# A change to a kernel

A Trainium2 kernel in Tile for eight cores. Each change is traced through the code before it is run; then its result is given, and at the end why.

## The inputs

From the reference program:

~~~python
kernel_name = 'mk_xattn_ffn_d1_seqx_r8_5ba744'
~~~

The reference program's inputs, by name, type and shape, before any split over the cores:

~~~text
x: bfloat16 [16, 256, 128]
ctx_768: bfloat16 [16, 1601, 96]
L0_xattn_Wq: bfloat16 [128, 1024]
L0_xattn_Wk: bfloat16 [96, 1024]
L0_xattn_Wv: bfloat16 [96, 1024]
L0_xattn_Wo: bfloat16 [1024, 128]
L0_xattn_bo: bfloat16 [128]
L0_ffn_router_weight: bfloat16 [32, 128]
L0_ffn_router_bias: bfloat16 [32]
L0_ffn_gate_w: bfloat16 [32, 64, 128]
L0_ffn_up_w: bfloat16 [32, 64, 128]
L0_ffn_down_w: bfloat16 [32, 128, 64]
L0_ffn_shared_gate_w: bfloat16 [128, 128]
L0_ffn_shared_up_w: bfloat16 [128, 128]
L0_ffn_shared_down_w: bfloat16 [128, 128]
~~~

## The kernel

This version passes the check below.

~~~python
from contextlib import ExitStack
from concourse import bass, mybir
from concourse.bass import MemoryType
from concourse.kernels.custom_comms.mesh import tile_mesh_allgather_device
F32 = mybir.dt.float32
F16 = mybir.dt.float16
BF16 = mybir.dt.bfloat16
ALU = mybir.AluOpType
ACTF = mybir.ActivationFunctionType
ENG = mybir.EngineType
PSUM = MemoryType.PSUM
NK = 1601
NT = 13
TAIL = NK - 12 * 128
def input_shard_spec():
    s = ("core_a", "core_b", "hbm")
    return {"x": (s, None, None), "ctx_768": (s, None, None)}
class Background:
    def __init__(self):
        self.step = 0
        self.queue = []
        self.pe = self.dve = 0
        self.forced = False
    def add(self, name, gen, due):
        at = next((k for k, i in enumerate(self.queue) if i[3] > due), len(self.queue))
        self.queue.insert(at, [name, gen, self.step, due])
    def run_one(self, item):
        try:
            pe, dve, wait = next(item[1])
            item[2] = self.step + wait
            self.pe -= pe
            self.dve -= dve
        except StopIteration:
            self.queue.remove(item)
    def fill(self, pe, dve):
        self.pe = min(self.pe + pe, pe)
        self.dve = min(self.dve + dve, dve)
        while self.pe > 0 and self.dve > 0:
            item = next((i for i in self.queue if i[2] <= self.step), None)
            if item is None:
                return
            self.run_one(item)
    def finish(self, name=None):
        while self.queue and (name is None or any(i[0] == name for i in self.queue)):
            self.forced = True
            self.run_one(self.queue[0])
            self.forced = False
def kernel(tc, ins, outs):
    nc = tc.nc
    out = outs[0]
    x_d, ctx_d = ins["x"], ins["ctx_768"]
    with ExitStack() as es:
        cp = es.enter_context(tc.tile_pool(name="const", bufs=1))
        wp = es.enter_context(tc.tile_pool(name="work", bufs=3))
        kp = es.enter_context(tc.tile_pool(name="kt", bufs=3))
        pp = es.enter_context(tc.tile_pool(name="pt", bufs=4))
        dp = es.enter_context(tc.tile_pool(name="dr", bufs=1, space=MemoryType.DRAM))
        ps_s = es.enter_context(tc.tile_pool(name="ps_s", bufs=3, space=PSUM))
        ps_a = es.enter_context(tc.tile_pool(name="ps_a", bufs=2, space=PSUM))
        ps_m = es.enter_context(tc.tile_pool(name="ps_m", bufs=3, space=PSUM))
        es.enter_context(tc.manual_schedule(engines={ENG.PE, ENG.Activation, ENG.DVE, ENG.Pool}))
        vcopy, acopy = nc.vector.tensor_copy, nc.scalar.copy
        def mm_tile(shape, dt=F32):
            return ps_m.tile(shape, dt, tag="mm", name="mm")
        x_sb = cp.tile([128, 4, 128], BF16, name="x_sb")
        ctx_sb = cp.tile([128, 2, NT, 96], BF16, name="ctx_sb")
        wq_sb = cp.tile([128, 1024], BF16, name="wq_sb")
        wk_sb = cp.tile([96, 1024], BF16, name="wk_sb")
        wv_sb = cp.tile([96, 1024], BF16, name="wv_sb")
        wo_sb = cp.tile([128, 8, 128], BF16, name="wo_sb")
        bo_sb = cp.tile([128, 128], BF16, name="bo_sb")
        rb_sb = cp.tile([128, 32], BF16, name="rb_sb")
        rw_sb = cp.tile([32, 128], BF16, name="rw_sb")
        g_sb = cp.tile([128, 17, 128], BF16, name="g_sb")
        u_sb = cp.tile([128, 17, 128], BF16, name="u_sb")
        d_sb = cp.tile([128, 17, 128], BF16, name="d_sb")
        ld = nc.sync.dma_start
        xv = x_d[:, :, :].rearrange("b (p j) h -> p b (j h)", p=128)
        xs = x_sb[:].rearrange("p (b j) h -> p b (j h)", b=2)
        cv = [ctx_d[b, 0:1536, :].rearrange("(p j) c -> p j c", p=128) for b in range(2)]
        ld(out=xs[:, 0, :], in_=xv[:, 0, :])
        ld(out=wq_sb[:, 0:512], in_=ins["L0_xattn_Wq"][:, 0:512])
        ld(out=wk_sb[:, 0:512], in_=ins["L0_xattn_Wk"][:, 0:512])
        ld(out=ctx_sb[:, 0, 0:6, :], in_=cv[0][:, 0:6, :])
        ld(out=wv_sb[:], in_=ins["L0_xattn_Wv"][:, :])
        ld(out=ctx_sb[:, 0, 6:12, :], in_=cv[0][:, 6:12, :])
        ld(out=ctx_sb[0:TAIL, 0, 12, :], in_=ctx_d[0, 1536:NK, :])
        ld(out=wq_sb[:, 512:1024], in_=ins["L0_xattn_Wq"][:, 512:1024])
        ld(out=wk_sb[:, 512:1024], in_=ins["L0_xattn_Wk"][:, 512:1024])
        ld(out=xs[:, 1, :], in_=xv[:, 1, :])
        ld(out=ctx_sb[:, 1, 0:12, :], in_=cv[1])
        ld(out=ctx_sb[0:TAIL, 1, 12, :], in_=ctx_d[1, 1536:NK, :])
        ld(out=rw_sb[:], in_=ins["L0_ffn_router_weight"][:, :])
        ld(out=bo_sb[:], in_=ins["L0_xattn_bo"][:].partition_broadcast(128))
        ld(out=rb_sb[:], in_=ins["L0_ffn_router_bias"][:].partition_broadcast(128))
        ld(out=wo_sb[:], in_=ins["L0_xattn_Wo"][:, :].rearrange("(c p) d -> p c d", p=128))
        ld(out=g_sb[:, 0:16, :], in_=ins["L0_ffn_gate_w"][:, :, :].rearrange("(c k) i h -> (k i) c h", k=2))
        ld(out=u_sb[:, 0:16, :], in_=ins["L0_ffn_up_w"][:, :, :].rearrange("(c k) i h -> (k i) c h", k=2))
        ld(out=d_sb[:, 0:16, :].rearrange("p c (k i) -> p (c k) i", k=2),
           in_=ins["L0_ffn_down_w"][:, :, :].rearrange("e h i -> h e i"))
        ld(out=g_sb[:, 16, :], in_=ins["L0_ffn_shared_gate_w"][:, :])
        ld(out=u_sb[:, 16, :], in_=ins["L0_ffn_shared_up_w"][:, :])
        ld(out=d_sb[:, 16, :], in_=ins["L0_ffn_shared_down_w"][:, :])
        idb = cp.tile([128, 128], BF16, name="idb")
        idh = cp.tile([128, 128], F16, name="idh")
        idf = cp.tile([128, 128], F32, name="idf")
        warm = cp.tile([128, 512], BF16, name="warm")
        nc.vector.memset(warm[:], 0.0)
        nc.gpsimd.memset(idf[:], 0.0)
        nc.gpsimd.affine_select(out=idf[:], in_=idf[:], compare_op=ALU.not_equal, fill=1.0, base=0,
                                pattern=[[-1, 128]], channel_multiplier=1)
        nhalf = cp.tile([128, 4], F32, name="nhalf")
        nc.gpsimd.memset(nhalf[:], -0.5)
        vcopy(out=idb[:], in_=idf[:])
        vcopy(out=idh[:], in_=idf[:])
        wt = mm_tile([128, 512])
        for _ in range(7):
            nc.tensor.matmul(wt[:], warm[:, 0:128], warm[:], start=True, stop=True)
        def ln_stats(src, mv, t):
            st = wp.tile([128, 6], F32, name="st", tag="st")
            nc.vector.bn_stats(out=st[:], in_=src)
            nc.vector.bn_aggr(out=mv[:, t, :], in_=st[:])
        def ln_rstd(mv, rs, t0, t1):
            nc.vector.tensor_scalar(out=rs[:, t0:t1], in0=mv[:, t0:t1, 1], scalar1=1e-5, scalar2=None, op0=ALU.add)
            nc.gpsimd.tensor_tensor(out=rs[:, t0:t1], in0=rs[:, t0:t1], in1=nhalf[:, t0:t1], op=ALU.pow)
        def ln_apply(dst, src, mv, rs, t):
            nc.vector.tensor_scalar(out=dst, in0=src, scalar1=mv[:, t, 0:1], scalar2=rs[:, t:t + 1],
                                    op0=ALU.subtract, op1=ALU.mult)
        xn = cp.tile([128, 4, 128], F16, name="xn")
        xnT = cp.tile([128, 512], F16, name="xnT")
        mva = cp.tile([128, 4, 2], F32, name="mva")
        rsa = cp.tile([128, 4], F32, name="rsa")
        def ln1_stats(b):
            for t in (2 * b, 2 * b + 1):
                ln_stats(x_sb[:, t, :], mva, t)
            ln_rstd(mva, rsa, 2 * b, 2 * b + 2)
        def ln1_apply(b):
            for t in (2 * b, 2 * b + 1):
                ln_apply(xn[:, t, :], x_sb[:, t, :], mva, rsa, t)
        def ln1_tr(b, eng):
            pt = mm_tile([128, 256], F16)
            for i in range(2):
                nc.tensor.transpose(pt[:, i * 128:(i + 1) * 128], xn[:, 2 * b + i, :], idh[:])
            eng(out=xnT[:, b * 256:(b + 1) * 256], in_=pt[:])
        ctxT = cp.tile([96, 2, NK], BF16, name="ctxT")
        def ctx_transpose(b, j0, j1, eng):
            pt = mm_tile([96, 1024], BF16)
            for j in range(j0, j1):
                n = 128 if j < 12 else TAIL
                nc.tensor.transpose(pt[:, (j - j0) * 128:(j - j0) * 128 + n], ctx_sb[0:n, b, j, :],
                                    idb[0:n, 0:n])
            n = min(NK, j1 * 128) - j0 * 128
            eng(out=ctxT[:, b, j0 * 128:j0 * 128 + n], in_=pt[:, 0:n])
        wqT = cp.tile([128, 8, 128], BF16, name="wqT")
        wkT = cp.tile([128, 8, 96], BF16, name="wkT")
        Am = cp.tile([128, 16, 96], F16, name="Am")
        QP = cp.tile([96, 2, 16, 256], F16, name="QP")
        def a_tr(p0, p1, e1, e2):
            n = p1 - p0
            t1 = mm_tile([128, 4, 128], BF16)
            for p in range(p0, p1):
                nc.tensor.transpose(t1[:, p - p0, :], wq_sb[:, p * 128:(p + 1) * 128], idb[:])
            e1(out=wqT[:, p0:p1, :], in_=t1[:, 0:n, :])
            t2 = mm_tile([128, 4, 96], BF16)
            for p in range(p0, p1):
                nc.tensor.transpose(t2[:, p - p0, :], wk_sb[:, p * 128:(p + 1) * 128], idb[0:96, 0:96])
            e2(out=wkT[:, p0:p1, :], in_=t2[:, 0:n, :])
        def a_mm(p0, p1, e1, e2):
            n = p1 - p0
            ms = [mm_tile([128, 4, 96]) for _ in range(2)]
            for p in range(p0, p1):
                for sd in range(2):
                    o = sd * 64
                    nc.tensor.matmul(ms[sd][:, p - p0, :], wqT[o:o + 64, p, :], wkT[o:o + 64, p, :],
                                     start=True, stop=True)
            av = Am[:].rearrange("c (p s) d -> c p s d", s=2)
            for sd, e in enumerate((e1, e2)):
                e(out=av[:, p0:p1, sd, :], in_=ms[sd][:, 0:n, :])
        def q_proj(b, p, eng=None):
            m = mm_tile([96, 2, 256])
            for i in range(2):
                nc.tensor.matmul(m[:, i, :], Am[:, 2 * p + i, :], xnT[:, b * 256:(b + 1) * 256], start=True, stop=True)
            (eng or vcopy)(out=QP[:, b, 2 * p:2 * p + 2, :], in_=m[:])
        VT = {}
        def v_alloc(b, p):
            if b == 0:
                VT[b, p] = kp.tile([128, NT, 2, 65], F16, name="vt", tag="vt")
            else:
                VT[b, p] = cp.tile([128, NT, 2, 65], F16, name="vt1_%d" % p)
            nc.gpsimd.memset(VT[b, p][:, :, :, 64:65], 1.0)
        def v_proj(b, p, c, eng=None):
            v = VT[b, p]
            j0, j1 = 4 * c, min(4 * c + 4, NT)
            n = 128 if c < 3 else TAIL
            m = mm_tile([128, 4, 2, 64])
            for j in range(j0, j1):
                nc.tensor.matmul(m[0:n, j - j0, :, :], ctxT[:, b, j * 128:j * 128 + n],
                                 wv_sb[:, p * 128:(p + 1) * 128], start=True, stop=True)
            (eng or vcopy)(out=v[0:n, j0:j1, :, 0:64], in_=m[0:n, 0:j1 - j0, :, :])
        ln1_stats(0)
        a_tr(0, 1, acopy, acopy)
        a_mm(0, 1, acopy, acopy)
        ln1_apply(0)
        ln1_tr(0, vcopy)
        ctx_transpose(0, 0, 4, acopy)
        q_proj(0, 0, vcopy)
        sel = cp.tile([32, 2048], F16, name="sel")
        tiny = cp.tile([128, 32], F32, name="tiny")
        gs_t = [cp.tile([128, 8], F32, name="gs%d" % t) for t in range(4)]
        def late_consts():
            nc.gpsimd.memset(sel[:], 1.0)
            nc.gpsimd.affine_select(out=sel[:], in_=sel[:], compare_op=ALU.is_ge, fill=0.0, base=0,
                                    pattern=[[1, 2048]], channel_multiplier=-64)
            nc.gpsimd.affine_select(out=sel[:], in_=sel[:], compare_op=ALU.is_ge, fill=0.0, base=63,
                                    pattern=[[-1, 2048]], channel_multiplier=64)
            nc.gpsimd.iota(tiny[:], pattern=[[-1, 32]], base=0, channel_multiplier=0,
                           allow_small_or_imprecise_dtypes=True)
            nc.gpsimd.tensor_scalar(out=tiny[:], in0=tiny[:], scalar1=1e-20, scalar2=0.0, op0=ALU.mult, op1=ALU.add)
            for t in range(4):
                nc.gpsimd.memset(gs_t[t][:], -3e38)
        gT = cp.tile([128, 17, 128], BF16, name="gT")
        uT = cp.tile([128, 17, 128], BF16, name="uT")
        dT = cp.tile([128, 17, 128], BF16, name="dT")
        rwT = cp.tile([128, 32], F32, name="rwT")
        xb = cp.tile([128, 4, 128], F32, name="xb")
        rbf = cp.tile([128, 32], F32, name="rbf")
        def w_tr(src, dst, c0, c1):
            pt = mm_tile([128, 4, 128], BF16)
            for c in range(c0, c1):
                nc.tensor.transpose(pt[:, c - c0, :], src[:, c, :], idb[:])
            vcopy(out=dst[:, c0:c1, :], in_=pt[:, 0:c1 - c0, :])
        def small_prep():
            pt = mm_tile([128, 32], BF16)
            nc.tensor.transpose(pt[:], rw_sb[:], idb[0:32, 0:32])
            vcopy(out=rwT[:], in_=pt[:])
            for t in range(4):
                nc.gpsimd.tensor_tensor(out=xb[:, t, :], in0=x_sb[:, t, :], in1=bo_sb[:], op=ALU.add)
            nc.gpsimd.tensor_copy(out=rbf[:], in_=rb_sb[:])
        bg = Background()
        def g_q(b, p, eng=None):
            q_proj(b, p, eng)
            yield 262, 598, 0
        def g_v(b, p):
            v_alloc(b, p)
            for c in range(4):
                v_proj(b, p, c)
                yield (264, 598, 0) if c < 3 else (66, 200, 0)
        def g_start():
            v_alloc(0, 0)
            v_proj(0, 0, 0)
            yield 264, 598, 0
            ctx_transpose(0, 4, 8, vcopy)
            yield 264, 600, 0
            v_proj(0, 0, 1)
            yield 264, 598, 0
            ctx_transpose(0, 8, 13, vcopy)
            yield 330, 700, 0
            v_proj(0, 0, 2)
            yield 264, 598, 0
            v_proj(0, 0, 3)
            yield 66, 200, 0
        def g_a(p0, p1):
            a_tr(p0, p1, vcopy, vcopy)
            yield 100 * (p1 - p0), 800, 1
            a_mm(p0, p1, vcopy, vcopy)
            yield 100 * (p1 - p0), 800, 0
        def g_b1():
            ln1_stats(1)
            yield 0, 700, 3
            ln1_apply(1)
            yield 0, 400, 1
            ln1_tr(1, vcopy)
            yield 131, 330, 0
            for j0, j1 in ((0, 4), (4, 8), (8, 12), (12, 13)):
                ctx_transpose(1, j0, j1, vcopy)
                yield 264, 598, 0
        def g_w():
            late_consts()
            small_prep()
            yield 66, 200, 0
            for s, d in ((g_sb, gT), (u_sb, uT), (d_sb, dT)):
                for c0 in range(0, 17, 4):
                    w_tr(s, d, c0, min(17, c0 + 4))
                    yield 264, 598, 0
        OT = [cp.tile([128, 8, 128], F16, name="oT%d" % t) for t in range(4)]
        RL = cp.tile([128, 64], F32, name="RL")
        fin_a = cp.tile([128, 3, 128], BF16, name="fin_a")
        fin_b = cp.tile([128, 128], BF16, name="fin_b")
        rl_used = [0]
        class Unit:
            def __init__(self, b, tiles, p):
                self.b, self.tiles, self.p = b, tiles, p
                self.nq = len(tiles)
                self.w = 128 * self.nq
                self.per = 2 // self.nq
                self.q0 = (tiles[0] % 2) * 128
                self.steps = [list(range(j, min(j + self.per, 12))) for j in range(0, 12, self.per)] + [[12]]
                self.acc = None
                self.sims, self.pts = {}, {}
            def rows(self, i):
                return 128 if self.steps[i][0] < 12 else TAIL
            def sim(self, i):
                if i == 0:
                    bg.finish("q%d_%d" % (self.b, self.p))
                s = ps_s.tile([128, self.per, 2, self.w], F32, name="s", tag="s")
                n = self.rows(i)
                for k, j in enumerate(self.steps[i]):
                    nc.tensor.matmul(s[0:n, k, :, :], ctxT[:, self.b, j * 128:j * 128 + n],
                                     QP[:, self.b, 2 * self.p:2 * self.p + 2, self.q0:self.q0 + self.w],
                                     start=True, stop=True)
                self.sims[i] = s
            def exp(self, i):
                n, nj = self.rows(i), len(self.steps[i])
                pt = pp.tile([128, self.per, 2, self.w], BF16, name="pt", tag="pt")
                nc.scalar.activation(out=pt[0:n, 0:nj, :, :], in_=self.sims.pop(i)[0:n, 0:nj, :, :], func=ACTF.Exp,
                                     scale=0.125)
                self.pts[i] = pt
            def av(self, i):
                if self.acc is None:
                    if (self.b, self.p) != (0, 0):
                        bg.finish("v%d_%d" % (self.b, self.p))
                    self.acc = ps_a.tile([128, 4, 128], F32, name="acc", tag="acc")
                n, pt = self.rows(i), self.pts.pop(i)
                for k, j in enumerate(self.steps[i]):
                    for h in range(2):
                        for t in range(self.nq):
                            nc.tensor.matmul(self.acc[:, h * self.nq + t, 0:65], pt[0:n, k, h, t * 128:t * 128 + 128],
                                             VT[self.b, self.p][0:n, j, h, :],
                                             start=(j == 0 and h == 0 and t == 0), stop=(j == 12),
                                             skip_group_check=True)
                if i == len(self.steps) - 1:
                    self.norm()
            def norm(self):
                nq, ns = self.nq, 2 * self.nq
                rl = RL[:, rl_used[0]:rl_used[0] + ns]
                rl_used[0] += ns
                nc.vector.reciprocal(out=rl, in_=self.acc[:, 0:ns, 64])
                on = wp.tile([128, 2, 2, 64], F16, name="on", tag="on")
                nc.vector.tensor_tensor(
                    out=on[:, 0:nq, :, :].rearrange("q t h d -> q h t d"),
                    in0=self.acc[:, 0:ns, 0:64].rearrange("q (h t) d -> q h t d", t=nq),
                    in1=rl.rearrange("q (h t) -> q h t", t=nq).unsqueeze(3).to_broadcast([128, 2, nq, 64]),
                    op=ALU.mult)
                def g():
                    yield 0, 100, 1
                    tp = mm_tile([128, nq, 128], F16)
                    for i in range(nq):
                        nc.tensor.transpose(tp[:, i, :], on[:, i, :, :], idh[:])
                    for i, t in enumerate(self.tiles):
                        vcopy(out=OT[t][:, self.p, :], in_=tp[:, i, :])
                    yield 66 * nq, 200 * nq, 0
                bg.add("fin%d_%d" % (self.tiles[0], self.p), g(), -1)
        def post_bufs(nt, key):
            n = nt * 128
            return dict(
                key=key, nt=nt, n=n, routed=0,
                x1=cp.tile([128, nt, 128], F32, name="x1" + key),
                xn2=cp.tile([128, nt, 128], F32, name="xn2" + key),
                xnTf=cp.tile([128, n], F32, name="xnTf" + key),
                xnTh=cp.tile([128, n], F16, name="xnTh" + key),
                wT=cp.tile([32, n], F16, name="wT" + key),
                hid=cp.tile([128, 17, n], F16, name="hid" + key),
                mv=cp.tile([128, 2, 2], F32, name="mv" + key),
                rs=cp.tile([128, 2], F32, name="rs" + key))
        def wo_mm(y, t, c):
            nc.tensor.matmul(y, OT[t][:, c, :], wo_sb[:, c, :], start=(c == 0), stop=(c == 7))
        def x1_stats(B, i, t, y):
            nc.vector.tensor_tensor(out=B["x1"][:, i, :], in0=y, in1=xb[:, t, :], op=ALU.add)
            ln_stats(B["x1"][:, i, :], B["mv"], i)
        def x1_transpose(B):
            tp = mm_tile([128, 512])
            for i in range(B["nt"]):
                nc.tensor.transpose(tp[:, i * 128:(i + 1) * 128], B["xn2"][:, i, :], idf[:])
            return tp[:, 0:B["n"]]
        def g_wo(B, tiles):
            for i, t in enumerate(tiles):
                y = mm_tile([128, 128])
                for c in range(4):
                    wo_mm(y[:], t, c)
                yield 264, 0, 0
                for c in range(4, 8):
                    wo_mm(y[:], t, c)
                x1_stats(B, i, t, y[:])
                yield 264, 500, 0
            nt = len(tiles)
            ln_rstd(B["mv"], B["rs"], 0, nt)
            yield 0, 100, 2
            for i in range(nt):
                ln_apply(B["xn2"][:, i, :], B["x1"][:, i, :], B["mv"], B["rs"], i)
            yield 0, 200 * nt, 1
            tp = x1_transpose(B)
            vcopy(out=B["xnTh"][:], in_=tp)
            vcopy(out=B["xnTf"][:], in_=tp)
            yield 132 * nt, 400 * nt, 1
        def router_logits(B):
            lg = mm_tile([128, B["nt"], 32])
            for i in range(B["nt"]):
                nc.tensor.matmul(lg[:, i, :], B["xnTf"][:, i * 128:(i + 1) * 128], rwT[:], start=True, stop=True)
            return lg
        def router_exp(B, lg):
            sc = wp.tile([128, B["nt"], 32], F32, name="sc", tag="sc")
            nc.scalar.activation(out=sc[:], in_=lg[:], func=ACTF.Exp, scale=-1.0)
            return sc
        def router_pick(B, sc, t, scale):
            nt = B["nt"]
            def tl(name, shape, dt=F32):
                return wp.tile([128] + shape, dt, name=name, tag=name)
            v = nc.vector
            v.tensor_scalar(out=sc[:], in0=sc[:], scalar1=1.0, scalar2=None, op0=ALU.add)
            yield
            v.reciprocal(out=sc[:], in_=sc[:])
            yield
            sf = tl("sf", [nt, 32])
            v.tensor_tensor(out=sf[:], in0=sc[:], in1=rbf[:].unsqueeze(1).to_broadcast([128, nt, 32]), op=ALU.add)
            yield
            m8 = tl("m8", [nt, 4, 8])
            for i in range(nt):
                for g in range(4):
                    v.max(out=m8[:, i, g, :], in_=sf[:, i, g * 8:(g + 1) * 8])
            yield
            g8 = tl("g8", [nt, 8])
            for i in range(nt):
                v.tensor_tensor(out=gs_t[t + i][:, 0:4], in0=m8[:, i, :, 0], in1=m8[:, i, :, 1], op=ALU.add)
            yield
            for i in range(nt):
                v.max(out=g8[:, i, :], in_=gs_t[t + i][:])
            yield
            tm = tl("tm", [nt, 32])
            for i in range(nt):
                v.scalar_tensor_tensor(out=tm[:, i, :].rearrange("p (g e) -> p g e", g=4),
                                       in0=gs_t[t + i][:, 0:4].unsqueeze(2).to_broadcast([128, 4, 8]),
                                       scalar=g8[:, i, 1:2],
                                       in1=sf[:, i, :].rearrange("p (g e) -> p g e", g=4),
                                       op0=ALU.is_ge, op1=ALU.mult)
            yield
            v.tensor_tensor(out=tm[:], in0=tm[:], in1=tiny[:].unsqueeze(1).to_broadcast([128, nt, 32]), op=ALU.add)
            yield
            t8 = tl("t8", [nt, 8])
            for i in range(nt):
                v.max(out=t8[:, i, :], in_=tm[:, i, :])
            yield
            ws = tl("wsel", [nt, 32])
            sm = tl("sm", [nt])
            for i in range(nt):
                v.scalar_tensor_tensor(out=ws[:, i, :], in0=tm[:, i, :], scalar=t8[:, i, 3:4], in1=sc[:, i, :],
                                       op0=ALU.is_ge, op1=ALU.mult, accum_out=sm[:, i:i + 1])
            yield
            v.tensor_scalar(out=sm[:], in0=sm[:], scalar1=1e-20, scalar2=None, op0=ALU.add)
            yield
            v.reciprocal(out=sm[:], in_=sm[:])
            yield
            wh = tl("wh", [nt, 32], F16)
            for i in range(nt):
                v.tensor_scalar(out=wh[:, i, :], in0=ws[:, i, :], scalar1=sm[:, i:i + 1], scalar2=scale, op0=ALU.mult,
                                op1=ALU.mult)
            B["wh"] = wh
        def router_T(B, tp, eng):
            for i in range(B["nt"]):
                nc.tensor.transpose(tp[:, i * 128:(i + 1) * 128], B["wh"][:, i, :], idh[:])
            eng(out=B["wT"][:], in_=tp)
        def g_router(B, t):
            lg = router_logits(B)
            yield 100, 0, 1
            sc = router_exp(B, lg)
            yield 0, 0, 1
            for _ in router_pick(B, sc, t, 1.25):
                yield 0, 150 * B["nt"], 1
            yield 0, 150, 1
            tp = mm_tile([32, 512], F16)
            router_T(B, tp[:, 0:B["n"]], vcopy)
            nc.sync.dma_start(out=B["wd"][:], in_=B["wT"][:])
            wv_ = B["wd"][:].rearrange("(c k) n -> k c n", k=2)
            for k in range(2):
                nc.sync.dma_start(out=B["wb"][k * 64:(k + 1) * 64, :, :], in_=wv_[k].partition_broadcast(64))
            B["routed"] = bg.step + 9
            yield 66 * B["nt"], 330, 0
        def chunk_gu(g, u, B, c):
            nc.tensor.matmul(g, gT[:, c, :], B["xnTh"][:], start=True, stop=True)
            nc.tensor.matmul(u, uT[:, c, :], B["xnTh"][:], start=True, stop=True)
        def g_chunk(B, cs):
            n, m = B["n"], len(cs)
            gu = mm_tile([128, 2, m, n])
            for i, c in enumerate(cs):
                chunk_gu(gu[:, 0, i, :], gu[:, 1, i, :], B, c)
            yield n * m, 0, 1
            th = wp.tile([128, m, n], F32, name="th", tag="th")
            nc.scalar.activation(out=th[:], in_=gu[:, 0], func=ACTF.Tanh, scale=0.5)
            t1 = wp.tile([128, m, n], F32, name="t1", tag="t1")
            nc.vector.scalar_tensor_tensor(out=t1[:], in0=th[:], scalar=1.0, in1=gu[:, 0], op0=ALU.add, op1=ALU.mult)
            yield 0, m * n + 80, 0
            h = B["hid"][:, cs[0]:cs[0] + m, :]
            if cs == [16]:
                nc.vector.scalar_tensor_tensor(out=h, in0=t1[:], scalar=0.5, in1=gu[:, 1], op0=ALU.mult, op1=ALU.mult)
            else:
                nc.vector.tensor_tensor(out=h, in0=t1[:], in1=gu[:, 1], op=ALU.mult)
            yield 0, m * n + 80, 0
        def g_hid(B):
            while not B["routed"] or (B["routed"] > bg.step and not bg.forced):
                yield 0, 0, 1
            for c in range(0, 16, 4):
                nc.vector.tensor_tensor(out=B["hid"][:, c:c + 4, :], in0=B["hid"][:, c:c + 4, :],
                                        in1=B["wb"][:, c:c + 4, :], op=ALU.mult)
                yield 0, 2 * B["n"] + 66, 0
        def g_down(B, i, t):
            y = mm_tile([128, 128])
            for c in range(17):
                nc.tensor.matmul(y[:], B["hid"][:, c, i * 128:(i + 1) * 128], dT[:, c, :],
                                 start=(c == 0), stop=(c == 16))
                if c % 6 == 5:
                    yield 400, 0, 0
            nc.vector.tensor_tensor(out=fin_a[:, t, :], in0=y[:], in1=B["x1"][:, i, :], op=ALU.add)
            yield 330, 200, 0
        def add_post(tiles, key, due):
            B = post_bufs(len(tiles), key)
            B["wd"] = dp.tile([32, B["n"]], F16, name="wd" + key)
            B["wb"] = cp.tile([128, 16, B["n"]], F16, name="wb" + key)
            def g():
                yield from g_wo(B, tiles)
                bg.add("rt" + key, g_router(B, tiles[0]), -1)
                m = 256 // B["n"]
                yield from g_chunk(B, [16])
                for c in range(0, 16, m):
                    yield from g_chunk(B, list(range(c, c + m)))
                yield from g_hid(B)
                for i, t in enumerate(tiles):
                    yield from g_down(B, i, t)
                if key == "b1a":
                    gather_a()
            bg.add("post" + key, g(), due)
        def pe_warm(n):
            w = ps_a.tile([128, 512], F32, name="acc", tag="acc")
            for _ in range(n):
                nc.tensor.matmul(w[:], warm[:, 0:128], warm[:], start=True, stop=True)
        def tail_ffn(y, t):
            B = post_bufs(1, "t")
            x1_stats(B, 0, t, y)
            ln_rstd(B["mv"], B["rs"], 0, 1)
            ln_apply(B["xn2"][:, 0, :], B["x1"][:, 0, :], B["mv"], B["rs"], 0)
            pe_warm(6)
            tp = x1_transpose(B)
            acopy(out=B["xnTf"][:], in_=tp)
            vcopy(out=B["xnTh"][:], in_=tp)
            lg = router_logits(B)
            sc = router_exp(B, lg)
            pick = router_pick(B, sc, t, 2.5)
            G, W = {}, {}
            def gu(k):
                cs = [16] if k == 4 else list(range(4 * k, 4 * k + 4))
                m = len(cs)
                g = ps_s.tile([128, 4, 128], F32, name="s", tag="s")
                u = g[:, 1:2, :] if k == 4 else ps_m.tile([128, 4, 128], F32, name="mm", tag="mm")[:]
                for i, c in enumerate(cs):
                    nc.tensor.matmul(g[:, i, :], gT[:, c, :], B["xnTh"][:], start=True, stop=True)
                sg = wp.tile([128, 4, 128], F16, name="sg", tag="sg")
                for i, c in enumerate(cs):
                    nc.tensor.matmul(u[:, i, :], uT[:, c, :], B["xnTh"][:], start=True, stop=True)
                nc.scalar.activation(out=sg[:, 0:m, :], in_=g[:, 0:m, :], func=ACTF.Silu)
                G[k] = (cs, sg, u)
            def t2(k):
                cs, sg, u = G[k]
                m = len(cs)
                nc.vector.tensor_tensor(out=B["hid"][:, cs[0]:cs[0] + m, :], in0=sg[:, 0:m, :], in1=u, op=ALU.mult)
            def wb(k):
                w = ps_a.tile([128, 4, 128], F32, name="acc", tag="acc")
                for i in range(4):
                    c = 4 * k + i
                    nc.tensor.matmul(w[:, i, :], sel[:, c * 128:(c + 1) * 128], B["wT"][:], start=True, stop=True)
                W[k] = wp.tile([128, 4, 128], F16, name="wbt", tag="wbt", bufs=4)
                acopy(out=W[k][:], in_=w[:])
            def hid(k):
                h = B["hid"][:, 4 * k:4 * k + 4, :]
                nc.vector.tensor_tensor(out=h, in0=h, in1=W[k][:], op=ALU.mult)
            gu(4)
            gu(0)
            gu(1)
            pe_warm(3)
            for _ in range(8):
                next(pick)
            t2(4)
            next(pick)
            t2(0)
            next(pick)
            t2(1)
            for _ in pick:
                pass
            gu(2)
            tp = ps_a.tile([32, 512], F16, name="acc", tag="acc")
            router_T(B, tp[:, 0:128], vcopy)
            t2(2)
            yd = ps_s.tile([128, 128], F32, name="s", tag="s")
            def down(k):
                for c in G[k][0]:
                    nc.tensor.matmul(yd[:], B["hid"][:, c, :], dT[:, c, :], start=(c == 16), stop=(c == 15))
            wb(0)
            wb(1)
            gu(3)
            down(4)
            hid(0)
            wb(2)
            hid(1)
            t2(3)
            wb(3)
            down(0)
            hid(2)
            down(1)
            hid(3)
            down(2)
            down(3)
            nc.vector.tensor_tensor(out=fin_b[:], in0=yd[:], in1=B["x1"][:, 0, :], op=ALU.add)
        every_a = cp.tile([128, 8, 384], BF16, name="every_a")
        every_b = cp.tile([128, 8, 128], BF16, name="every_b")
        ov = out[:, :, :].rearrange("(r b) (p j) h -> b j p r h", r=8, p=128, j=2)
        groups = [list(range(8))]
        def gather_a():
            tile_mesh_allgather_device(tc, every_a[:], fin_a[:].rearrange("p t h -> p (t h)"),
                                       "R p f -> S p R f", replica_groups=groups)
            nc.sync.dma_start(out=out[:, :, :].rearrange("(r b) (p j) h -> b p r (j h)", r=8, p=128)[0],
                              in_=every_a[:, :, 0:256])
            nc.sync.dma_start(out=ov[1, 0], in_=every_a[:, :, 256:384])
        def gather_b():
            tile_mesh_allgather_device(tc, every_b[:], fin_b[:], "R p f -> S p R f", replica_groups=groups)
            nc.sync.dma_start(out=ov[1, 1], in_=every_b[:])
        units = [Unit(0, [0, 1], p) for p in range(8)] + [Unit(1, [2], p) for p in range(8)] + \
                [Unit(1, [3], p) for p in range(8)]
        flat = [(u, i) for u in units for i in range(len(u.steps))]
        flat[0][0].sim(0)
        flat[1][0].sim(1)
        bg.add("start", g_start(), 1)
        bg.add("a1", g_a(1, 4), 8)
        bg.add("a2", g_a(4, 8), 40)
        for p in range(1, 8):
            bg.add("q0_%d" % p, g_q(0, p), 13 * p - 3)
            bg.add("v0_%d" % p, g_v(0, p), 13 * p - 1)
        bg.add("b1", g_b1(), 70)
        bg.add("w", g_w(), 90)
        for p in range(8):
            bg.add("q1_%d" % p, g_q(1, p), 102 + 7 * p - 3)
            bg.add("v1_%d" % p, g_v(1, p), 104 + 7 * p - 1)
        prev = None
        for s, (u, i) in enumerate(flat):
            bg.step = s
            ui = units.index(u)
            if ui == 8 and i == 2:
                bg.finish("fin0_7")
                add_post([0, 1], "b0", 160)
            if ui == 16 and i == 2:
                bg.finish("fin2_7")
                add_post([2], "b1a", 210)
            u.exp(i)
            if s + 2 < len(flat):
                flat[s + 2][0].sim(flat[s + 2][1])
            if prev:
                prev[0].av(prev[1])
            bg.fill(*((205, 450) if u.b == 0 else (205, 520)))
            prev = (u, i)
        yw = mm_tile([128, 128])
        bg.finish("fin3_6")
        for c in range(7):
            wo_mm(yw[:], 3, c)
        prev[0].av(prev[1])
        bg.finish()
        wo_mm(yw[:], 3, 7)
        tail_ffn(yw[:], 3)
        gather_b()
~~~

## The check

Each version is built for the chip and then run in the instruction-level simulator with its race detector on. The run must end, and the outputs must be finite and agree with the reference within bounds. A version can fail by a data race, a semaphore race, a deadlock, NaN or inf, wrong values, a read of memory that it has not written, or a refusal by the build. The simulator fills memory that was never written with NaN and refuses most reads of bytes that still belong to an earlier tile. Tile gives a tile its slot at its first write; tiles of one tag take their slots in the order in which the code first writes them, while other ready work may be reordered; a deadlock over slots is found when the kernel is built.

## Change 1, to the kernel above

~~~diff
--- before.py
+++ after.py
@@ -342,7 +342,7 @@
                     in1=rl.rearrange("q (h t) -> q h t", t=nq).unsqueeze(3).to_broadcast([128, 2, nq, 64]),
                     op=ALU.mult)
                 def g():
-                    yield 0, 100, 1
+                    yield 0, 100, 3
                     tp = mm_tile([128, nq, 128], F16)
                     for i in range(nq):
                         nc.tensor.transpose(tp[:, i, :], on[:, i, :, :], idh[:])
@@ -384,14 +384,14 @@
                 yield 264, 500, 0
             nt = len(tiles)
             ln_rstd(B["mv"], B["rs"], 0, nt)
-            yield 0, 100, 2
+            yield 0, 100, 3
             for i in range(nt):
                 ln_apply(B["xn2"][:, i, :], B["x1"][:, i, :], B["mv"], B["rs"], i)
-            yield 0, 200 * nt, 1
+            yield 0, 200 * nt, 2
             tp = x1_transpose(B)
             vcopy(out=B["xnTh"][:], in_=tp)
             vcopy(out=B["xnTf"][:], in_=tp)
-            yield 132 * nt, 400 * nt, 1
+            yield 132 * nt, 400 * nt, 2
         def router_logits(B):
             lg = mm_tile([128, B["nt"], 32])
             for i in range(B["nt"]):
@@ -465,7 +465,7 @@
             yield 0, 0, 1
             for _ in router_pick(B, sc, t, 1.25):
                 yield 0, 150 * B["nt"], 1
-            yield 0, 150, 1
+            yield 0, 150, 2
             tp = mm_tile([32, 512], F16)
             router_T(B, tp[:, 0:B["n"]], vcopy)
             nc.sync.dma_start(out=B["wd"][:], in_=B["wT"][:])
@@ -651,7 +651,7 @@
                 flat[s + 2][0].sim(flat[s + 2][1])
             if prev:
                 prev[0].av(prev[1])
-            bg.fill(*((205, 450) if u.b == 0 else (205, 520)))
+            bg.fill(*((215, 480) if u.b == 0 else (250, 600)))
             prev = (u, i)
         yw = mm_tile([128, 128])
         bg.finish("fin3_6")
~~~

### Trace

1. The diff, hunk by hunk.
- `g()` in `norm`: first yield wait 1 → 3. This delays the `mm` tile, the read of `on` (tag `on`, 3 slots) and the writes of `OT`.
- `g_wo`: waits 2→3, 1→2, 1→2 around `mv`/`rs`, `xn2` and the `mm` tile of `x1_transpose`.
- `g_router`: the wait before `router_T` 1→2 (`wh`, `mm`, `wT`).
- Main loop: `bg.fill` budget (205, 450) → (215, 480) for b=0, and (205, 520) → (250, 600) for b=1. This moves all background work in program order, and with it the tags `mm` (3 slots) and `vt` (3 slots).

2. Does the longer fin wait let `OT` be read too early? Fins have due -1, so they head the queue. `bg.finish("fin0_7")`, `"fin2_7"`, `"fin3_6"` and the last `bg.finish()` run `queue[0]` until they are gone, whatever the wait. Tag `on` gains one tile per 7 or 13 steps and is held about 3. Closed.

3. Can q0_1 read `Am` before `a_mm`, while a1 waits one step? `a_tr(1, 4)` costs (300, 800), more than the caps 215 and 480, so the loop stops and a1 is ready at the next step. For a2 the cost is (400, 800): the same. Closed.

4. Can `v_alloc` run ahead of the `vt` slots? `kp` has bufs=3, so v0_p takes the slot of v0_(p-3), whose last reader is unit p-3's final `av`, issued at step 13(p-2), before that step's fill. Limits: v0_3 at 13, v0_4 at 26, v0_5 at 39, v0_6 at 52, v0_7 at 65.

5. Budgets by hand, (pe, dve) after each fill, new numbers. Step 0: (-49, -118); 3: (-262, -576); 6: start ends, `a_tr`, (-247, -734); 8: `a_mm`; 10: q0_1. Step 14: `finish("v0_1")` forces the fin and c2, c3, leaving (-177, -786). Step 16: q0_2; 17–21: v0_2; 22: q0_3; 23: v0_3 begins, legal. Step 27: v0_3 ends, a2's `a_tr`; 29: `a_mm`; 31: q0_4, (-185, -518); 33–36: v0_4, legal.

6. Step 37: q0_5. Step 38: v0_5 c0, one step before its limit. The DVE copy waits for unit 2's `av(12)`, but only one `mm` tile is pending, so PE reaches that `av` at step 39. Closed there.

7. Step 43: v0_5 ends and b1 starts, (149, -544); 45: q0_6; 46–51: the rest of b1. Its three-step wait cannot reach q1_0, because v0_6 and w lie between. Step 53: v0_6 c0, legal; 57: c3, (85, -38). Step 58: q0_7, (-47, -156).

8. Step 59: (168, 324) is positive, so v0_7 starts with c0, → (-96, -274). The slots hold v0_4, v0_5, v0_6; v0_4 is free only after unit 4's `av(12)` at step 65. Step 60: c1, (-145, -392). Step 61: c2, (-194, -510). Step 62: (21, -30), nothing. Step 63: (215, 450) → c3, then `g_w` with `small_prep`.

9. Followed through the engines: the Pool memset of v0_7 waits for v0_4's slot. The DVE copy of c0 writes the same tile and waits; `manual_schedule` lists DVE, so the copies of c1 and c2 stand behind it. c0, c1, c2 occupy all three `mm` slots. At step 63 PE's matmul of c3 needs a fourth. `manual_schedule` lists PE as well, so unit 4's `av` at steps 64 and 65 cannot overtake it. The ring: c3 matmul → DVE copy of c0 → slot of v0_4 → unit 4's `av(12)` → c3 matmul.

10. Does the old budget avoid it? With (205, 450) the same count gives q0_7 at step 61 and v0_7 c0 at 63, c1 at 64: two `mm` tiles before step 65, with one slot spare. That agrees with its passing.

11. The b=1 budget: v1 tiles are in `cp` with own names, so they have no `vt` ring. Router and chunk tiles hold `mm` across one-step waits; that part comes later than step 63 and is not decisive.

12. The ring of step 9 is fixed by program order on PE and DVE, independent of timing, and is met before any output. The forecast is a deadlock over `mm` and `vt` slots, probably found at build.

Verdict before the run: it deadlocks (chance of passing: 4 in 100).

### Result

The version deadlocked.

~~~text
concourse.bass_interp.DeadlockException: Deadlock detected!
Tile vt_1038 (needed by I-1039, InstMemset from kernel.py::190) is waiting for a slot of tag 'vt' (without tag= or offset=, a tile's tag is its name) of pool 'kt' (bufs=3); all of that tag's slots are held by vt_696, vt_763, vt_958.
Tile mm_1090 (needed by I-1091, InstMatmult from kernel.py::197) is waiting for a slot of tag 'mm' (without tag= or offset=, a tile's tag is its name) of pool 'ps_m' (bufs=3); all of that tag's slots are held by mm_1040, mm_1054, mm_1068.
If the tiles on a line above must be live at the same time, raise bufs= for their tag or give some of them another tag.
Core 0, ins I-1059, InstTensorCopy from kernel.py::199 deadlocked waiting for instruction I-1045, InstTensorCopy from kernel.py::199 to start in instruction I-1059
Core 0, ins I-1073, InstTensorCopy from kernel.py::199 deadlocked waiting for instruction I-1059, InstTensorCopy from kernel.py::199 to start in instruction I-1073
Core 0, ins I-1092, InstTensorCopy from kernel.py::199 deadlocked waiting for instruction I-1091, InstMatmult from kernel.py::197 to complete in instruction I-1092
Core 0, ins I-1093, InstMemset from kernel.py::211 deadlocked waiting for instruction I-1039, InstMemset from kernel.py::190 to start in instruction I-1093
Core 0, ins I-1094, InstTensorScalarAffineSelect from kernel.py::212 deadlocked waiting for instruction I-1093, InstMemset from kernel.py::211 to complete in instruction I-1094
Core 0, ins I-1095, InstTensorScalarAffineSelect from kernel.py::214 deadlocked waiting for instruction I-1094, InstTensorScalarAffineSelect from kernel.py::212 to complete in instruction I-1095
Core 0, ins I-1096, InstIota from kernel.py::216 deadlocked waiting for instruction I-1095, InstTensorScalarAffineSelect from kernel.py::214 to start in instruction I-1096
[cut]
~~~

## Trying a fix

Steps 8 and 9 found it: `vt_1038`, memset I-1039, is v0_7; copies I-1045, I-1059 and I-1073 hold `mm_1040`, `mm_1054` and `mm_1068`; I-1091 is c3's matmul. `g_v` must not start before step 13(p-2); gating it keeps the new budgets.

~~~diff
--- before.py
+++ after.py
@@ -242,4 +242,6 @@
             yield 262, 598, 0
         def g_v(b, p):
+            while b == 0 and bg.step < 13 * (p - 2):
+                yield 0, 0, 1
             v_alloc(b, p)
             for c in range(4):
~~~

At step 13(p-2) the final `av` of unit p-3 is already issued, so no projection copy can wait behind its own matmuls. Forced calls for v0_p come later still. While v0_7 waits, `g_w` fills the gap; b1 stays ahead of it and never meets q1_0 unfinished. No space is added. The remaining risk is the b=1 part, where router, chunk and output tiles share three `mm` slots under the new waits; its interleaving was not counted. Chance of passing: 82 in 100.

The patched version passed the check.

The run confirms that gating `g_v` removes the deadlock with all new waits and budgets kept; it was not run on a chip. "`g_v` must not start before step 13(p-2)" is stricter than needed: trace step 6 has v0_5 start at 38, one step early, and the first build got past it. The patch gives up that early start and moves v0_7 to step 65 or later. The b=1 risk did not show; no hunk was tested alone.

## Why change 1 failed

The deciding rule comes from the code and the message: under `manual_schedule`, emission order on an engine is kept, so a tile must not be claimed so far before its slot's last reader that the work between exhausts another tag. `v_alloc` never asks whether a slot is free. In the first kernel only the pace protected these lines: two chunks, then the `av`.

On a chip. The build stops while the instructions are being ordered, so no program exists and nothing reaches a chip.

The trace in hindsight. Steps 8 and 9 decided it, and they hold. The budgets of steps 5 to 8 recount exactly, down to the empty step 62 and c3 at step 63. The `sel` memset standing behind the Pool memset of the waiting tile confirms that this tile is v0_7, since `g_w` follows it in the queue. Step 10's old-pace count also recounts with the old waits. Step 6's early v0_5 is settled as harmless: the build got past it. Step 11's b=1 budget is not reached in the failing build, but the patched version keeps `(250, 600)` and the longer waits and passed, so they are harmless there. Whether the new budget with the old fin wait would also deadlock was not run. No second fault showed.

To carry over. When a change alters the pace of interleaved background work, recount at which step each rotating tile is claimed against the step of its slot's last reader, and count how many slots of other tags the work emitted between the two can use up.
